# A change to a kernel

A Trainium2 kernel in raw Bass. Each change is traced through the code before it is run; then its result is given, and at the end why.

## The inputs

From the reference program:

~~~python
kernel_name = 'mk_flamingo_gated_d2_seqx_r4_c03db0'
~~~

The reference program's inputs, by name, type and shape:

~~~text
x: float32 [4, 512, 512]
ctx_1024: float32 [4, 512, 256]
g_xattn: float32 [2]
g_ffn: float32 [2]
L0_xattn_in_proj_w: float32 [512, 256]
L0_xattn_conv_w: float32 [512, 4]
L0_xattn_conv_b: float32 [512]
L0_xattn_x_proj_w: float32 [48, 512]
L0_xattn_dt_proj_w: float32 [512, 16]
L0_xattn_dt_proj_b: float32 [512]
L0_xattn_A_log: float32 [512, 16]
L0_xattn_D: float32 [512]
L0_ffn_gate_w: float32 [512, 8]
L0_ffn_w1: float32 [8, 512, 256]
L0_ffn_b1: float32 [8, 256]
L0_ffn_w2: float32 [8, 256, 512]
L0_ffn_b2: float32 [8, 512]
L0_ffn_shared_w1: float32 [512, 512]
L0_ffn_shared_b1: float32 [512]
L0_ffn_shared_w2: float32 [512, 512]
L0_ffn_shared_b2: float32 [512]
L1_xattn_Wq: float32 [128, 256]
L1_xattn_bq: float32 [128]
L1_xattn_Wk: float32 [128, 256]
L1_xattn_bk: float32 [128]
L1_ffn_W1: float32 [2048, 512]
L1_ffn_W2: float32 [512, 2048]
L1_ffn_W3: float32 [2048, 512]
~~~

## The kernel

This version passes the check below. Parts that the changes do not touch are left out, as marked.

~~~python
import itertools
from contextlib import ExitStack
import concourse.bass as bass
from concourse import mybir
F32 = mybir.dt.float32
F16 = mybir.dt.float16
U32 = mybir.dt.uint32
ALU = mybir.AluOpType
ACT = mybir.ActivationFunctionType
AX_X = mybir.AxisListType.X
P = 128
B, L, D = 4, 512, 512
# ... lines 13 to 15 left out
H = 2048
ET, LT, DT, CT = DI // P, L // P, D // P, C // P
HT = (NE * HE + SH) // P
GR = HT // 2
FT = H // P
TT = B * LT
RT = 2 * TT + NE - 1
WS = 64.0
EPS = 1e-5
SLOTS = 8
def scan_block(nc, w, x, ctx_t, x1, xn_rows, b_rows, kept, shared):
# ... lines 27 to 32 left out
    with ExitStack() as stack:
        def sb(name, shape, dt=F32):
            return stack.enter_context(nc.sbuf_tensor("s_" + name, shape, dt))
        def sem(name):
            return stack.enter_context(nc.semaphore("scan_" + name))
# ... lines 38 to 51 left out
        xn = sb("xn", [P, LT, D])
# ... lines 53 to 226 left out
        def _(pool):
            def rstd_of(b):
                pool.wait_ge(stat_done, STATS * (b + 1))
                nc.gpsimd.tensor_scalar(var_eps[:], squares[:], 1.0 / D, EPS, ALU.mult, ALU.add).then_inc(var_done, 1)
# ... lines 231 to 233 left out
                nc.gpsimd.tensor_tensor(shift[:], neg_mean[:], rstd[:], ALU.mult).then_inc(rstd_done, 1)
            def ahead_rstd():
                pool.wait_ge(shared.first_stat, STATS)
                nc.gpsimd.tensor_scalar(ahead[:, 3], ahead[:, 2], 1.0 / D, EPS, ALU.mult, ALU.add).then_inc(shared.first_rstd, 1)
# ... lines 238 to 240 left out
                nc.gpsimd.tensor_tensor(ahead[:, 5], ahead[:, 1], ahead[:, 4], ALU.mult).then_inc(shared.first_rstd, 1)
            def lost_of(b, tiles):
                pool.wait_ge(soft, ET + 2 * b)
                for e in tiles:
                    nc.gpsimd.tensor_tensor(delta[b % 2][:, e, :], sp_y[:, e, :], delta[b % 2][:, e, :], ALU.subtract)\
# ... lines 246 to 256 left out
            def du_of(b, tiles):
                pool.wait_ge(drive_done, unit(b - 1, 0, 0))
                for e in tiles:
                    pool.wait_ge(delta_done, ET * b + e + 1)
                    nc.gpsimd.tensor_tensor(du[b % 2][:, e, :], delta[b % 2][:, e, :], u[:, e, :], ALU.mult).then_inc(du_done, 1)
            def mul_of(b, i):
                pool.wait_ge(sz_done, 2 * (b + 1))
                pool.wait_ge(add_done, added(b, NS - 1, i))
                nc.gpsimd.tensor_tensor(sz[:, i, :], acc[b % 2][:, i, :], sz[:, i, :], ALU.mult).then_inc(mul_done, 1)
            def drive_of(b, n, j):
# ... lines 267 to 271 left out
                nc.gpsimd.tensor_tensor(drive[:, k % RING], du[b % 2][:, 2 * j:2 * j + 2, :],
                                        b_all[:, n, :].unsqueeze(1).broadcast_to([P, 2, L]), ALU.mult).then_inc(drive_done, 1)
# ... lines 274 to 307 left out
        def _(act):
# ... lines 309 to 319 left out
            def proj_of(b):
# ... lines 321 to 324 left out
                nc.scalar.activation(proj[:], work[0][0:64, :], ACT.Copy).then_inc(proj_done, 1)
            def c_of(b):
                act.wait_ge(xproj_done, 2 * b + 2)
                nc.scalar.activation(c_col[:, b % 2], work[1][:, 0:LT * 64].rearrange("p (t c) -> p t c", t=LT), ACT.Copy)\
                    .then_inc(c_done, 1)
            def sum_of(b, tiles):
# ... lines 331 to 334 left out
                for i in tiles:
                    nc.scalar.activation(xn[:, i, :], xs[:, b % 2, i, :], ACT.Copy, accum_out=total[:, i:i + 1]).then_inc(stat_done, 1)
            def mean_of(b):
# ... lines 338 to 340 left out
                nc.scalar.mul(neg_mean[:], total[:], -1.0 / D).then_inc(stat_done, 1)
# ... lines 342 to 347 left out
            def norm_of(b, tiles):
# ... lines 349 to 351 left out
                for i in tiles:
                    nc.scalar.activation(xn[:, i, :], xs[:, b % 2, i, :], ACT.Identity, bias=shift[:, i:i + 1],
                                         scale=rstd[:, i:i + 1]).then_inc(xn_done, 1)
            def ahead_sum(i):
# ... lines 356 to 358 left out
                nc.scalar.activation(shared.xn[:, 0, i, :], kept.x0[:, i, :], ACT.Copy, accum_out=ahead[:, 0, i:i + 1])\
                    .then_inc(shared.first_stat, 1)
            def ahead_mean():
                act.wait_ge(shared.first_stat, LT)
                nc.scalar.mul(ahead[:, 1], ahead[:, 0], -1.0 / D).then_inc(shared.first_stat, 1)
# ... lines 364 to 367 left out
            def ahead_norm(i):
                act.wait_ge(shared.first_rstd, 3)
                nc.scalar.activation(shared.xn[:, 0, i, :], kept.x0[:, i, :], ACT.Identity, bias=ahead[:, 5, i:i + 1],
                                     scale=ahead[:, 4, i:i + 1]).then_inc(shared.first_xn, 1)
# ... lines 372 to 388 left out
            def exp_of(b):
                act.wait_ge(abs_done, ET * (b + 1))
                nc.scalar.activation(sp_y[:], sp_y[:], ACT.Exp, scale=-1.0).then_inc(exp_done, 1)
# ... lines 392 to 404 left out
            def first_exp():
                for e in range(ET):
# ... lines 407 to 410 left out
                    nc.scalar.activation(sp_y[:, e, :], sp_y[:, e, :], ACT.Exp, scale=-1.0).then_inc(exp_done, 1)
            def skip_of(b):
# ... lines 413 to 415 left out
                for e in range(ET):
                    nc.scalar.activation(sp_y[:, e, :], u[:, e, :], ACT.Copy, scale=cols[:, 2, e:e + 1])\
                        .then_inc(skip_done, 1)
            def init_of(b, i):
# ... lines 420 to 423 left out
                nc.scalar.activation(acc[b % 2][:, i, :], turned[g % 2][:], ACT.Copy).then_inc(init_done, 1)
            def scaled_of(b, n):
                if n == 0:
                    act.wait_ge(delta_done, ET * B)
                for i in range(ADDED, LT):
# ... lines 429 to 432 left out
                    nc.scalar.activation(scaled[:, n % 2, i - ADDED, :], turned[g % 2][:], ACT.Copy,
                                         scale=c_col[:, b % 2, i, 48 + n:49 + n]).then_inc(scaled_done, 1)
            def z_of(b, i):
# ... lines 436 to 439 left out
                nc.scalar.activation(sz[:, i, :], turned[g % 2][:], ACT.Copy).then_inc(z_done, 1)
# ... lines 441 to 444 left out
            def decay_of(b, n, j):
# ... lines 446 to 450 left out
                for h in (0, 1):
                    e = 2 * j + h
                    nc.scalar.activation(decay[k % 2][:, h, 1:], delta[b % 2][:, e, 1:], ACT.Exp, scale=a_neg[:, e, n:n + 1])\
                        .then_inc(decay_done, 1)
            for e in range(ET):
                act.wait_ge(inproj_done, e + 1)
                nc.scalar.activation(x_pad[:, e, TAPS - 1:], decay[e // 2][:, e % 2, :], ACT.Copy).then_inc(x_pad_done, 1)
# ... lines 458 to 543 left out
        def _(dve):
            def first_rounded(e):
                dve.wait_ge(exp_done, e + 1)
                nc.vector.tensor_scalar(delta[0][:, e, :], sp_y[:, e, :], 1.0, 1.0, ALU.add, ALU.subtract).then_inc(soft, 1)
# ... lines 548 to 551 left out
            def first_lost(e):
                dve.wait_ge(soft, e + 1)
                nc.vector.tensor_tensor(delta[0][:, e, :], sp_y[:, e, :], delta[0][:, e, :], ALU.subtract).then_inc(lost_done, 1)
# ... lines 555 to 558 left out
            def first_delta(tiles):
# ... lines 560 to 563 left out
                for e in tiles:
                    dve.wait_ge(delta_done, e + 1)
                    nc.vector.tensor_tensor(du[0][:, e, :], delta[0][:, e, :], u[:, e, :], ALU.mult).then_inc(du_done, 1)
            def scan_of(b, n, j):
# ... lines 568 to 576 left out
                nc.vector.tensor_tensor_scan(dst, by, add, 0.0, ALU.mult, ALU.add).then_inc(scan_done, 1)
            def add_of(b, n, tiles):
                if n == 0 and tiles[0] == 0:
                    dve.wait_ge(c_done, b + 1)
                for i in tiles:
# ... lines 582 to 587 left out
                    nc.vector.scalar_tensor_tensor(acc[b % 2][:, i, :], turned[g % 2][:], c_col[:, b % 2, i, 48 + n:49 + n],
                                                   acc[b % 2][:, i, :], ALU.mult, ALU.add).then_inc(add_done, 1)
# ... lines 590 to 594 left out
            def x1_of(b, tiles=range(LT)):
                for i in tiles:
                    dve.wait_ge(mul_done, LT * b + i + 1)
                    nc.vector.scalar_tensor_tensor(xs[:, b % 2, i, :], sz[:, i, :], tanh_g[:, 0:1], xs[:, b % 2, i, :],
                                                   ALU.mult, ALU.add).then_inc(x1_done, 1)
            def last_mul(b, tiles):
                dve.wait_ge(sz_done, 2 * (b + 1))
                for i in tiles:
                    dve.wait_ge(add_done, added(b, NS - 1, i))
                    nc.vector.tensor_tensor(sz[:, i, :], acc[b % 2][:, i, :], sz[:, i, :], ALU.mult).then_inc(mul_done, 1)
            dve.wait_ge(cols_in, 16)
            dve.wait_ge(filled, 4)
            for e in range(ET):
                dve.wait_ge(x_pad_done, e + 1)
                for k in range(TAPS):
                    seen, tap = x_pad[:, e, k:k + L], cols[:, 3 + k, e:e + 1]
                    if k:
                        dve.wait_ge(tap_added, TAPS * e + k)
                        nc.vector.scalar_tensor_tensor(x_conv[:, e, :], seen, tap, x_conv[:, e, :], ALU.mult, ALU.add)\
# ... lines 614 to 617 left out
            for k in range(TAPS):
                for c in range(CT):
                    nc.vector.tensor_tensor(w_tap[:, k, c, :], w_in[:, c, :], tap_rows[:, k, :], ALU.mult).then_inc(taps_done, 1)
# ... lines 621 to 777 left out
class Kept:
    EARLY = 8
    def __init__(self, nc, stack):
        def sb(name, shape, dt=F32):
            return stack.enter_context(nc.sbuf_tensor("kept_" + name, shape, dt))
        self.early_in = stack.enter_context(nc.semaphore("kept_early_in"))
        self.x0 = sb("x0", [P, LT, D])
# ... lines 785 to 792 left out
        self.hada, self.b_qk, self.gates = parts[3:]
    def next_stage(self, w):
        return ((self.ctxs, w["ctx_t"][0].rearrange("(c p) l -> p c l", p=P)), (self.w_q, w["w_q"]), (self.w_k, w["w_k"]),
                (self.b_qk[:, 0:1], w["b_q"]), (self.b_qk[:, 1:2], w["b_k"]), (self.hada, w["hadamard"]),
                (self.gates[:, 0:1], w["g_xattn"][1:2].partition_broadcast(P)),
                (self.gates[:, 1:2], w["g_ffn"][1:2].partition_broadcast(P)))
class Shared:
    CONSTS = 12
    def __init__(self, nc, stack, kept):
        def sb(name, shape, dt=F32):
            return stack.enter_context(nc.sbuf_tensor("shared_" + name, shape, dt))
        def sem(name):
            return stack.enter_context(nc.semaphore("shared_" + name))
        self.rest = sb("rest", [P, B - 1, LT, D])
        self.xn = sb("xn", [P, 2, LT, D])
# ... lines 808 to 811 left out
        sizes = (NE * TT, TT, RT, TT, P, P, DT * NE, HT, 2, D)
# ... lines 813 to 831 left out
def moe_block(nc, w, x1s, xn_rows, expert_out, w_mix, kept, shared):
# ... lines 833 to 841 left out
    MIXC = D // 8
    with ExitStack() as stack:
        def sb(name, shape, dt=F32):
            return stack.enter_context(nc.sbuf_tensor("m_" + name, shape, dt))
        def sem(name):
            return stack.enter_context(nc.semaphore("moe_" + name))
# ... lines 848 to 855 left out
        pick16 = sb("pick16", [GR, GR * P], F16)
        gw = sb("gw", [P, 2, DT * NE], F16)
        bd = sb("bd", [GR, 2, D], F16)
        lower16 = sb("lower16", [P, P], F16)
        ones16 = sb("ones16", [P, P], F16)
        up = sb("up", [P, 2, HT, DT, P], F16)
        dn = sb("dn", [P, 2, HT, D], F16)
        xs = [kept.x0, *(xs_rest[:, b] for b in range(B - 1))]
        lane_hot = xn[:, 0].rearrange("p t d -> p (t d)").bitcast(F16).rearrange("p (k q) -> p k q", q=P)
        reached = xn[:, 1].rearrange("p t d -> p (t d)")[:, 0:2 * TT * RT].rearrange("p (k r) -> p k r", r=RT)
        tile_hot = xn[:, 1].rearrange("p t d -> p (t d)").bitcast(F16)[:, 4 * TT * RT:6 * TT * RT].rearrange("p (k r) -> p k r", r=RT)
# ... lines 867 to 870 left out
        xt = sb("xt", [P, 3, 2, DT, L], F16)
# ... lines 872 to 881 left out
        member16 = sb("member16", [P, NE, TT], F16)
        restart = sb("restart", [P, NE, TT])
        upto = sb("upto", [P, NE, TT])
        upto16 = sb("upto16", [P, NE, TT], F16)
# ... lines 886 to 888 left out
        tiles = sb("tiles", [P, NE])
# ... lines 890 to 901 left out
        h16 = sb("h16", [P, 2, 2, L], F16)
# ... lines 903 to 948 left out
        mix_in = sem("mix_in")
# ... lines 950 to 1016 left out
        def _(pool):
            STAGES = 4
            GROUPS = D // MIXC
            def load_mix(c):
                if c:
                    pool.wait_ge(mixed, 2 * STAGES * c)
                pool.dma_start(mix[:, c % 2], w["w_out"][:, :, c * MIXC:(c + 1) * MIXC]).then_inc(mix_in, 16)
            def mix_stage(c, stage):
                if stage == 0:
                    pool.wait_ge(mix_in, 16 * (c + 1))
# ... lines 1027 to 1033 left out
                for half_of, op in ((0, ALU.add), (1, ALU.subtract)):
                    nc.gpsimd.tensor_tensor(dst[:, :, half_of, :], src[:, :, 0, :], src[:, :, 1, :], op).then_inc(mixed, 1)
            def store_mix(c):
                pool.wait_ge(mixed, 2 * STAGES * (c + 1))
                pool.dma_start(w_mix[:, :, c * MIXC:(c + 1) * MIXC], mix[:, c % 2]).then_inc(mix_out, 16)
# ... lines 1039 to 1076 left out
        def _(act):
            def split_up(k):
                j = ORDER[k]
                act.wait_ge(raw_in[k % 2], 32 * (k // 2 + 1))
                nc.scalar.activation(up[:, 0, 2 * j:2 * j + 2].rearrange("p t c q -> p t (c q)"), raw_up[k % 2], ACT.Copy, scale=WS)\
                    .then_inc(split_hi, 1)
            def split_down(k):
                j = ORDER[k]
                nc.scalar.activation(dn[:, 0, 2 * j:2 * j + 2], raw_dn[:, k % 2], ACT.Copy, scale=WS).then_inc(split_hi, 1)
# ... lines 1086 to 1088 left out
            def turn_hi(b):
                for c in range(DT):
# ... lines 1091 to 1093 left out
                    nc.scalar.activation(xt[:, b % 3, 0, c, :], prep[(USES * b + c) % 2][:], ACT.Copy).then_inc(xT_hi, 1)
            def shared_hi(g):
# ... lines 1096 to 1099 left out
                nc.scalar.activation(hid[:, g % 2, :], bank_up[g % 2][:], ACT.Gelu, bias=b_up[:, h:h + 1], scale=1.0 / WS)\
# ... lines 1101 to 1104 left out
                nc.scalar.activation(h16[:, g % 2, 0, :], hid[:, g % 2, :], ACT.Copy).then_inc(hi_done, 1)
# ... lines 1106 to 1110 left out
            nc.scalar.activation(gw[:, 0, :], small[:], ACT.Copy, scale=WS).then_inc(small_hi, 1)
            nc.scalar.activation(bd[:, 0, :], b_down[:], ACT.Copy, scale=WS).then_inc(small_hi, 1)
            nc.scalar.activation(pick16[:], pick, ACT.Copy).then_inc(small_hi, 1)
            nc.scalar.activation(lower16[:], lower[:], ACT.Copy).then_inc(small_hi, 1)
            split(1)
            for g in range(SHARED):
# ... lines 1117 to 1121 left out
                if g == RANK_AFTER + 1:
                    act.wait_ge(diff_done, 1)
                    nc.scalar.activation(e1[:], diff[:], ACT.Exp, scale=1.0 / WS).then_inc(e1_done, 1)
            def rows_split(t, side):
# ... lines 1126 to 1128 left out
                nc.scalar.activation(xt[:, side, 0, :, 0:P], prep[side][:].rearrange("p (c q) -> p c q", q=P), ACT.Copy)\
                    .then_inc(rows_hi, 1)
            def routed(t, ring, n, e):
# ... lines 1132 to 1137 left out
                for m in (0, 1):
                    ins = nc.scalar.activation(hid[:, side, m * P:(m + 1) * P], bank_up[side][:, m * P:(m + 1) * P], ACT.Gelu,
                                               bias=b_up[:, bass.ds(e[1] * 2 + m, 1)], scale=1.0 / WS)
# ... lines 1141 to 1144 left out
                nc.scalar.activation(h16[:, side, 0, 0:2 * P], hid[:, side, 0:2 * P], ACT.Copy).then_inc(e_hi, 1)
# ... lines 1146 to 1151 left out
        def _(dve):
# ... lines 1153 to 1157 left out
            def split_up(k):
                j = ORDER[k]
                dve.wait_ge(split_hi, 2 * k + 1)
                nc.vector.scalar_tensor_tensor(up[:, 1, 2 * j:2 * j + 2].rearrange("p t c q -> p t (c q)"), raw_up[k % 2], WS,
                                               up[:, 0, 2 * j:2 * j + 2].rearrange("p t c q -> p t (c q)"),
                                               ALU.mult, ALU.subtract).then_inc(split_lo, 1)
            def split_down(k):
                j = ORDER[k]
                dve.wait_ge(split_hi, 2 * k + 2)
                nc.vector.scalar_tensor_tensor(dn[:, 1, 2 * j:2 * j + 2], raw_dn[:, k % 2], WS, dn[:, 0, 2 * j:2 * j + 2],
                                               ALU.mult, ALU.subtract).then_inc(split_lo, 1)
# ... lines 1169 to 1180 left out
            def norm_of(b):
# ... lines 1182 to 1187 left out
                for i in range(LT):
                    t = LT * b + i
                    nc.vector.tensor_scalar(xn[:, b % 2, i, :], xs[b][:, i, :], mv[:, t, 0:1], rstd[:, t:t + 1],
                                            ALU.subtract, ALU.mult).then_inc(xn_done, 1)
            def turn_lo(b):
                for c in range(DT):
                    dve.wait_ge(xT_hi, DT * b + c + 1)
                    nc.vector.tensor_tensor(xt[:, b % 3, 1, c, :], prep[(USES * b + c) % 2][:], xt[:, b % 3, 0, c, :], ALU.subtract)\
# ... lines 1196 to 1208 left out
            def members():
                nc.vector.tensor_tensor(diff[:], top[:, :, 1], top[:, :, 0], ALU.subtract).then_inc(diff_done, 1)
# ... lines 1211 to 1217 left out
                link(nc.vector.tensor_tensor_scan(upto[:].rearrange("p e t -> p (e t)"), restart[:].rearrange("p e t -> p (e t)"),
                                                  member[:].rearrange("p e t -> p (e t)"), 0.0, ALU.mult, ALU.add))
                nc.vector.tensor_copy(upto16[:], upto[:]).then_inc(member_done, 1)
            def places():
# ... lines 1222 to 1227 left out
                link(nc.vector.tensor_tensor_scan(ends[:], restart[:, 0:NE, 1], tiles[:], 0.0, ALU.mult, ALU.add))
                link(nc.vector.tensor_tensor(base[:], ends[:], tiles[:], ALU.subtract))
                link(nc.vector.scalar_tensor_tensor(rank[:], over(base[:], 2, [P, NE, TT]), float(P), rank[:], ALU.mult, ALU.add))
                for k in (0, 1):
                    ins = nc.vector.tensor_tensor(place[:, k], chosen[:, k], rank[:], ALU.mult)
# ... lines 1233 to 1240 left out
            def reach():
# ... lines 1242 to 1248 left out
                link(nc.vector.scalar_tensor_tensor(low[:], high[:], float(-P), slots, ALU.mult, ALU.add))
                link(nc.vector.tensor_scalar_add(low[:], low[:], float(P)))
            def tile_of():
                link(nc.vector.tensor_tensor(reached[:, :, 0:RT - 1], reached[:, :, 0:RT - 1], reached[:, :, 1:RT], ALU.subtract))
                for k in (0, 1):
                    rows = slice(TT * k, TT * (k + 1))
                    nc.vector.tensor_tensor(tile_hot[:, rows], reached[:, rows], over(token_no[:], 2, [P, TT, RT]), ALU.mult)\
# ... lines 1256 to 1265 left out
            def token_gates():
# ... lines 1267 to 1269 left out
                link(nc.vector.tensor_tensor(ge[:, 2, :], e1[:], ge[:, 1, :], ALU.mult))
                nc.vector.tensor_scalar_mul(scaled[:], ge[:, 1:3, :], scale_out[:])
            def shared_lo(g):
                dve.wait_ge(hi_done, g + 1)
                nc.vector.tensor_tensor(h16[:, g % 2, 1, :], hid[:, g % 2, :], h16[:, g % 2, 0, :], ALU.subtract).then_inc(h_done, 1)
            def x1s_of(b):
                dve.wait_ge(down_done, ST * (b + 1))
                for i in range(LT):
                    nc.vector.scalar_tensor_tensor(xs[b][:, i, :], bank_out[i][:], scale_out[:], xs[b][:, i, :],
                                                   ALU.mult, ALU.add).then_inc(x1s_done, 1)
# ... lines 1280 to 1284 left out
            link(nc.vector.tensor_scalar_mul(scale_out[:], tanh_g[:, 0:1], 1.0 / WS))
            dve.wait_ge(small_hi, 2)
            nc.vector.scalar_tensor_tensor(gw[:, 1, :], small[:], WS, gw[:, 0, :], ALU.mult, ALU.subtract).then_inc(small_lo, 1)
            nc.vector.scalar_tensor_tensor(bd[:, 1, :], b_down[:], WS, bd[:, 0, :], ALU.mult, ALU.subtract).then_inc(small_lo, 1)
# ... lines 1289 to 1326 left out
            def rows_split(t, side):
                dve.wait_ge(rows_hi, t + 1)
                nc.vector.tensor_tensor(xt[:, side, 1, :, 0:P], prep[side][:].rearrange("p (c q) -> p c q", q=P),
                                        xt[:, side, 0, :, 0:P], ALU.subtract).then_inc(prep_read, 1)
            def y_of(t, side, n, e):
# ... lines 1332 to 1334 left out
                nc.vector.scalar_tensor_tensor(y[:, side, :], bias, WS, bank_out[side][:], ALU.mult, ALU.add).then_inc(out_free, 1)
            def routed(t, ring, n, e):
# ... lines 1337 to 1342 left out
                nc.vector.tensor_tensor(h16[:, side, 1, 0:2 * P], hid[:, side, 0:2 * P], h16[:, side, 0, 0:2 * P], ALU.subtract)\
# ... lines 1344 to 1350 left out
        def _(pe):
# ... lines 1352 to 1362 left out
            def logits(b):
# ... lines 1364 to 1366 left out
                for i in range(LT):
                    n = 0
                    for c in range(DT):
                        for xh, wh in ((0, 0), (0, 1), (1, 0)):
                            mm = nc.tensor.matmul(dst[:, i * NE:(i + 1) * NE], xt[:, b % 3, xh, c, i * P:(i + 1) * P],
# ... lines 1372 to 1389 left out
            def shared_up(g):
# ... lines 1391 to 1397 left out
                for c in range(DT):
                    for wh, xh in ((0, 0), (0, 1), (1, 0)):
                        mm = nc.tensor.matmul(bank_up[g % 2][:], up[:, wh, NE * 2 + g % ST, c, :], xt[:, b % 3, xh, c, :],
# ... lines 1401 to 1403 left out
            def shared_down(g):
                b = g // ST
                if g % ST == 0:
# ... lines 1407 to 1410 left out
                    for i in range(LT):
                        for hl in (0, 1):
                            nc.tensor.matmul(bank_out[i][:], pick16[:, NE * P:(NE + 1) * P], bd[:, hl, :], start=(hl == 0), stop=False)
# ... lines 1414 to 1444 left out
            def up_products(side, e):
                for m in (0, 1):
                    n = 0
                    for c in range(DT):
                        for wh, xh in ((0, 0), (0, 1), (1, 0)):
                            wt = up[:, wh, bass.ds(e * 2 + m, 1), c, :].rearrange("p o q -> p (o q)")
                            yield bank_up[side][:, m * P:(m + 1) * P], wt, xt[:, side, xh, c, 0:P], n == 0, n == 3 * DT - 1
# ... lines 1452 to 1477 left out
                if downs:
                    product(*downs[-1]).then_inc(e_down, 1)
            def last_down(t, side, e):
                pe.wait_ge(e_lo, t + 1)
                pe.wait_ge(out_free, t + 1)
                for args in down_products(side, e):
                    mm = product(*args)
                mm.then_inc(e_down, 1)
            pe.wait_ge(tables_done, 1)
            pe.wait_ge(split_lo, 2 * len(ORDER))
            pe.wait_ge(gelu_done, SHARED)
            rows_turn(0, 0, 0)
            last = tiles_of(pe, routed, mybir.EngineType.PE)
            for t in (RT - 2, RT - 1):
                last_down(t, t % 2, last[t - RT + 2])
def ffn_block(nc, w, ctx_t, x1s, expert_out, w_mix, out, kept):
    FIRST_AT = dict(experts=2, norm2=3, qk=3, energy=4, exp=6, xq=6, probT=8, product=10, norm3=11, xT=13)
# ... lines 1495 to 1501 stand in the diff
            return stack.enter_context(nc.sbuf_tensor("f_" + name, shape, dt))
        def sem(name):
            return stack.enter_context(nc.semaphore("ffn_" + name))
        ident, hada, gates, w_q, w_k, b_qk, ctxs = kept.ident, kept.hada, kept.gates, kept.w_q, kept.w_k, kept.b_qk, kept.ctxs
        where, gate = kept.where, kept.gate
        tanh_g = sb("tanh_g", [P, 2])
        scale_x = sb("scale_x", [P, 1])
# ... lines 1509 to 1515 stand in the diff
        qk = sb("qk", [P, 2, L])
        xs = [kept.x0, sb("xs", [P, LT, D])]
        xn = sb("xn", [P, LT, D])
        stat = sb("stat", [P, LT, 6])
        mv = sb("mv", [P, LT, 2])
        var_eps = sb("var_eps", [P, LT])
        rstd = sb("rstd", [P, LT])
        neg_max = sb("neg_max", [P, LT])
        total = sb("total", [P, LT])
        inv = sb("inv", [P, LT])
        energy = sb("energy", [P, LT, L])
        prob = sb("prob", [P, LT, L])
        probT = sb("probT", [P, 2, LT, L], F16)
# ... lines 1529 to 1534 stand in the diff
        bank_g = stack.enter_context(nc.psum_tensor("ffn_g", [P, 512], F32))
        bank_u = stack.enter_context(nc.psum_tensor("ffn_u", [P, 512], F32))
        prep = [stack.enter_context(nc.psum_tensor(f"ffn_prep{i}", [P, 512], F32)) for i in range(2)]
        bank_out = [stack.enter_context(nc.psum_tensor(f"ffn_out{i}", [P, 512], F32)) for i in range(LT)]
        x_in = [sem("x_in_even"), sem("x_in_odd")]
        ctx_in = sem("ctx_in")
        inv_done = sem("inv_done")
# ... lines 1542 to 1548 stand in the diff
        split_hi = sem("split_hi")
        split_lo = sem("split_lo")
        half_set = sem("half_set")
        tanh_done = sem("tanh_done")
        var_done = sem("var_done")
        rstd_done = sem("rstd_done")
        xn_done = sem("xn_done")
        filled = [sem("filled0"), sem("filled1")]
        qk_done = sem("qk_done")
        max_done = sem("max_done")
        energy_done = sem("energy_done")
        exp_done = sem("exp_done")
        prob_done = sem("prob_done")
        xq_hi = sem("xq_hi")
        xq_done = sem("xq_done")
        probT_hi = sem("probT_hi")
        probT_done = sem("probT_done")
        x3_done = sem("x3_done")
# ... lines 1567 to 1614 left out
            return n + 1 if n < 1 else n + LT
        def mix_bank(t):
            return prep[t % 2]
        def two(t, first):
            return (2 * (t - first), 2 * (t - first) + 1) if first <= t <= first + 1 else ()
        @block.sync
        def _(sp):
            def load(b):
                sp.wait_ge(filled[1], USES * (b - 1) + K // 2 + 1)
                sp.dma_start(ctxs, ctx_t[b].rearrange("(c p) l -> p c l", p=P)).then_inc(ctx_in, 16)
                if b >= 2:
                    sp.wait_ge(out_sent[b % 2], 16 * (b // 2))
                sp.dma_start(xs[b % 2][:], x1s[b].rearrange("(t p) d -> p t d", p=P)).then_inc(x_in[b % 2], 16)
            def raw_of(t):
                if t >= 2:
                    sp.wait_ge(split_hi, 2 * (t - 1))
                    sp.wait_ge(split_lo, 2 * (t - 1))
                sp.dma_start(raw[:, t % 2, 0], w["w_gate"][:, t, :]).then_inc(raw_in[t % 2], 16)
# ... lines 1633 to 1651 stand in the diff
            mix_of((14, 15))
            for t in range(6, FT):
                raw_of(t)
            for b in range(B):
                if 2 <= b + 1 < B:
                    load(b + 1)
                if b + 1 < B:
                    sp.wait_ge(out_done, LT * (b + 1))
                    sp.dma_start(out[b].rearrange("(t p) d -> p t d", p=P), xs[b % 2][:]).then_inc(out_sent[b % 2], 16)
            for i in range(LT):
                sp.wait_ge(out_done, LT * (B - 1) + i + 1)
                sp.dma_start(out[B - 1, i * P:(i + 1) * P], xs[(B - 1) % 2][:, i, :]).then_inc(out_sent[(B - 1) % 2], 16)
            sp.wait_ge(out_sent[0], 16 * (B // 2))
            sp.wait_ge(out_sent[1], 16 * (B // 2 - 1 + LT))
        @block.gpsimd
        def _(pool):
            nc.gpsimd.memset(half[:], -0.5).then_inc(half_set, 1)
            pool.wait_ge(half_set, 1)
            for n in range(2 * B):
                if n % 2 == 0:
                    b = n // 2
                    if b:
                        full(pool, XT + 3, b - 1)
                        pool.wait_ge(x3_done, LT * b)
                    for i in range(LT):
                        t = LT * b + i
                        for k, dst in enumerate((xn, second)):
                            pool.indirect_dma_start(dst[:, i, :], None, expert_out.rearrange("t p d -> (t p) d"),
                                                    bass.IndirectOffsetOnAxis(where[:, k, t:t + 1], 0)).then_inc(y_in[i], 16)
                if n == 1:
                    for i in range(LT):
                        pool.wait_ge(var_done, i + 2)
                        nc.gpsimd.tensor_tensor(rstd[:, i:i + 1], var_eps[:, i:i + 1], half[:, i:i + 1], ALU.pow).then_inc(rstd_done, 1)
                else:
                    pool.wait_ge(var_done, norms(n))
                    nc.gpsimd.tensor_tensor(rstd[:], var_eps[:], half[:], ALU.pow).then_inc(rstd_done, 1)
        @block.scalar
        def _(act):
            def split(t):
# ... lines 1691 to 1696 stand in the diff
                    nc.scalar.activation(wo[:, 0, t, :], mix_bank(t)[:], ACT.Copy, scale=MIX).then_inc(mix_hi, 1)
            def qk_of(b):
                if b:
                    full(act, ENERGY + 3, b - 1)
                full(act, Q, b)
                nc.scalar.activation(qk[:, 0, :], bank(Q, b)[:], ACT.Identity, bias=b_qk[:, 0:1]).then_inc(qk_done, 1)
                full(act, K, b)
                nc.scalar.activation(qk[:, 1, :], bank(K, b)[:], ACT.Identity, bias=b_qk[:, 1:2]).then_inc(qk_done, 1)
            def copy_energy(b, tiles):
                for i in tiles:
                    full(act, ENERGY + i, b)
                    if b >= 2 and i == 0:
                        act.wait_ge(exp_done, LT * b)
                    nc.scalar.activation(energy[:, i, :], bank(ENERGY + i, b)[:], ACT.Copy).then_inc(energy_done, 1)
            def exp_of(b):
                for i in range(LT):
                    act.wait_ge(max_done, LT * b + i + 1)
                    if b and i == 0:
# ... lines 1715 to 1717 left out
            def normalise_first():
                for i in range(LT):
                    act.wait_ge(inv_done, i + 1)
                    nc.scalar.activation(prob[:, i, :], prob[:, i, :], ACT.Copy, scale=inv[:, i:i + 1]).then_inc(prob_done, 1)
            def copy_xq(b, tiles):
                for c in tiles:
# ... lines 1724 to 1726 left out
                    nc.scalar.activation(xq[:, 0, c, :], bank(XQ + c, b)[:], ACT.Copy).then_inc(xq_hi, 1)
            def copy_probT(b, tiles):
                for c in tiles:
                    full(act, PROBT + c, b)
                    if b and c == 0:
                        act.wait_ge(x3_done, LT * b)
                    nc.scalar.activation(probT[:, 0, c, :], bank(PROBT + c, b)[:], ACT.Copy, scale=PROBS).then_inc(probT_hi, 1)
            def turn_hi(b, tiles):
                for c in tiles:
                    full(act, XT + c, b)
                    if b >= 2 and c == 0:
                        act.wait_ge(down_done, FT * (b - 1))
                    nc.scalar.activation(xt[:, b % 2, 0, c, :], bank(XT + c, b)[:], ACT.Copy).then_inc(xT_hi, 1)
            def tile(t, side, b, first):
                act.wait_ge(g_done, t + (FT * b + 1))
                if not first:
                    act.wait_ge(hid_done, t + (FT * b - 1))
# ... lines 1744 to 1755 stand in the diff
                at = LATER_AT if b else FIRST_AT
# ... lines 1757 to 1765 stand in the diff
                            qk_of(b + 1)
                        copy_energy(b + 1, two(t, at["energy"]))
                        if t == at["exp"]:
                            exp_of(b + 1)
                        copy_xq(b + 1, two(t, at["xq"]))
                        copy_probT(b + 1, two(t, at["probT"]))
                        turn_hi(b + 1, two(t, at["xT"]))
        @block.vector
        def _(dve):
            links = [0]
            def link(ins):
                links[0] += 1
                ins.then_inc(chain, 1)
                dve.wait_ge(chain, links[0])
            def split(t):
                dve.wait_ge(split_hi, 2 * t + 2)
# ... lines 1782 to 1787 stand in the diff
                    nc.vector.scalar_tensor_tensor(wo[:, 1, t, :], mix_bank(t)[:], MIX, wo[:, 0, t, :], ALU.mult, ALU.subtract)\
                        .then_inc(mix_lo, 1)
            def add_expert(b, i):
                t = LT * b + i
                dve.wait_ge(y_in[i], 32 * (b + 1))
                link(nc.vector.scalar_tensor_tensor(xs[b % 2][:, i, :], xn[:, i, :], gate[:, 0, t:t + 1], xs[b % 2][:, i, :],
                                                    ALU.mult, ALU.add))
                nc.vector.scalar_tensor_tensor(xs[b % 2][:, i, :], second[:, i, :], gate[:, 1, t:t + 1], xs[b % 2][:, i, :],
                                               ALU.mult, ALU.add).then_inc(x2_done, 1)
            def add_experts(b):
                dve.wait_ge(x_in[b % 2], 16 * ((b + 1) // 2))
                for i in range(LT):
                    add_expert(b, i)
            def stats_of(b, ready, target, i):
                dve.wait_ge(ready, target)
                return nc.vector.bn_stats(stat[:, i, :], xs[b % 2][:, i, :])
            def variance(ins):
                link(ins)
# ... lines 1806 to 1809 left out
            def norm_of(n, b):
# ... lines 1811 to 1814 left out
                for i in range(LT):
                    nc.vector.tensor_scalar(xn[:, i, :], xs[b % 2][:, i, :], mv[:, i, 0:1], rstd[:, i:i + 1],
                                            ALU.subtract, ALU.mult).then_inc(xn_done, 1)
            def norm_tile(i):
                dve.wait_ge(rstd_done, i + 2)
                nc.vector.tensor_scalar(xn[:, i, :], xs[0][:, i, :], mv[:, i, 0:1], rstd[:, i:i + 1],
                                        ALU.subtract, ALU.mult).then_inc(xn_done, 1)
# ... lines 1822 to 1843 left out
            def xq_lo(b, tiles):
                for c in tiles:
                    dve.wait_ge(xq_hi, DT * b + c + 1)
                    nc.vector.tensor_tensor(xq[:, 1, c, :], bank(XQ + c, b)[:], xq[:, 0, c, :], ALU.subtract).then_inc(xq_done, 1)
            def probT_lo(b, tiles):
                for c in tiles:
                    dve.wait_ge(probT_hi, LT * b + c + 1)
                    nc.vector.scalar_tensor_tensor(probT[:, 1, c, :], bank(PROBT + c, b)[:], PROBS, probT[:, 0, c, :],
                                                   ALU.mult, ALU.subtract).then_inc(probT_done, 1)
            def x3_of(b, tiles):
                for i in tiles:
                    full(dve, PRODUCT + i, b)
                    nc.vector.scalar_tensor_tensor(xs[b % 2][:, i, :], bank(PRODUCT + i, b)[:], scale_x[:], xs[b % 2][:, i, :],
                                                   ALU.mult, ALU.add).then_inc(x3_done, 1)
            def turn_lo(b, tiles):
                for c in tiles:
                    dve.wait_ge(xT_hi, DT * b + c + 1)
                    nc.vector.tensor_tensor(xt[:, b % 2, 1, c, :], bank(XT + c, b)[:], xt[:, b % 2, 0, c, :], ALU.subtract)\
                        .then_inc(xT_lo, 1)
            def tile(t, side, b, first):
                dve.wait_ge(silu_done, t + (FT * b + 1))
                dve.wait_ge(u_done, t + (FT * b + 1))
                nc.vector.scalar_tensor_tensor(hid[:, side, :], bank_u[:], 1.0 / WS, sg[:, side, :], ALU.mult, ALU.mult).then_inc(hid_done, 1)
# ... lines 1867 to 1871 left out
                nc.vector.tensor_tensor(h16[:, side, 1, :], hid[:, side, :], h16[:, side, 0, :], ALU.subtract).then_inc(h_done, 1)
            def out_of(b):
                dve.wait_ge(down_done, FT * (b + 1))
                for i in range(LT):
                    nc.vector.scalar_tensor_tensor(xs[b % 2][:, i, :], bank_out[i][:], scale_out[:], xs[b % 2][:, i, :],
                                                   ALU.mult, ALU.add).then_inc(out_done, 1)
            dve.wait_ge(tanh_done, 1)
            nc.vector.tensor_scalar_mul(scale_out[:], tanh_g[:, 1:2], 1.0 / WS)
            nc.vector.tensor_scalar_mul(scale_x[:], tanh_g[:, 0:1], 1.0 / PROBS)
            for i in range(LT):
                add_expert(0, i)
                ins = stats_of(0, x2_done, i + 1, i)
                if i < LT - 1:
                    max_of(0, (i,))
            variance(ins)
            max_of(0, (LT - 1,))
            norm_of(0, 0)
            inverse_first()
# ... lines 1890 to 1895 stand in the diff
                link(stats_of(0, x3_done, i + 1, i))
                link(nc.vector.bn_aggr(mv[:, i, :], stat[:, i, :]))
                nc.vector.tensor_scalar_add(var_eps[:, i:i + 1], mv[:, i, 1:2], EPS).then_inc(var_done, 1)
                if i:
                    norm_tile(i - 1)
            norm_tile(LT - 1)
            turn_lo(0, range(DT))
            mix((0, 1))
            for b in range(B):
                at = LATER_AT if b else FIRST_AT
# ... lines 1906 to 1914 stand in the diff
                            add_experts(b + 1)
                        if t == at["norm2"]:
                            stats_and_norm(2 * b + 2, b + 1, x2_done, LT * (b + 2))
                        max_of(b + 1, two(t, at["energy"]))
                        if t == at["exp"]:
                            normalise(b + 1)
                        xq_lo(b + 1, two(t, at["xq"]))
                        probT_lo(b + 1, two(t, at["probT"]))
                        x3_of(b + 1, two(t, at["product"]))
                        if t == at["norm3"]:
                            stats_and_norm(2 * b + 3, b + 1, x3_done, LT * (b + 2))
                        turn_lo(b + 1, two(t, at["xT"]))
                out_of(b)
        @block.tensor
        def _(pe):
            def fill(mm, use):
                mm.then_inc(filled[use % 2], 1)
            def queries(b):
# ... lines 1933 to 1961 left out
            def turn_prob(b, tiles):
                for c in tiles:
                    pe.wait_ge(prob_done, LT * (b + 1))
                    empty(pe, PROBT + c, b)
                    for i in range(LT):
                        mm = nc.tensor.transpose(bank(PROBT + c, b)[:, i * P:(i + 1) * P], prob[:, i, c * P:(c + 1) * P], ident)
                    fill(mm, PROBT + c)
            def product(b, tiles):
                for i in tiles:
                    pe.wait_ge(xq_done, DT * (b + 1))
                    pe.wait_ge(probT_done, LT * (b + 1))
                    empty(pe, PRODUCT + i, b)
                    n = 0
                    for c in range(DT):
                        for xh, ph in ((0, 0), (0, 1), (1, 0)):
                            mm = nc.tensor.matmul(bank(PRODUCT + i, b)[:], xq[:, xh, c, i * P:(i + 1) * P], probT[:, ph, c, :],
                                                  start=(n == 0), stop=(n == 3 * DT - 1))
                            n += 1
# ... lines 1980 to 1991 stand in the diff
                if b == 0:
                    pe.wait_ge(split_lo, 2 * (t + 1))
                if not first:
                    pe.wait_ge(hid_done, t + FT * b)
                for weight, dst, done in ((wg, bank_g, g_done), (wl, bank_u, u_done)):
                    n = 0
                    for c in range(DT):
                        if first:
                            pe.wait_ge(xT_lo, c + 1)
                        for wh, xh in ((0, 0), (0, 1), (1, 0)):
                            mm = nc.tensor.matmul(dst[:], at(weight[:, wh, :, c, :], t), xt[:, b % 2, xh, c, :],
                                                  start=(n == 0), stop=(n == 3 * DT - 1))
                            n += 1
                    mm.then_inc(done, 1)
            def tile_down(t, side, b, first=False, last=False):
                pe.wait_ge(h_done, t + (FT * b + 1))
                for i in range(LT):
# ... lines 2009 to 2020 left out
            for b in range(B):
# ... lines 2022 to 2024 left out
                for t in range(FT + 1):
                    if t < FT:
                        tile_up(t, b, first=b == 0 and t == 0)
                    if b == 0:
                        mix(MIX_UP.get(t, ()))
# ... lines 2030 to 2035 left out
                    if b == 0:
                        mix(MIX_DOWN.get(t, ()))
# ... lines 2038 to 2045 left out
def layout(a):
    import numpy as np
    def tiles(m, p=P):
# ... lines 2049 to 2064 left out
    return {
# ... lines 2066 to 2077 left out
        "w_down": np.ascontiguousarray(down.reshape(HT, P, D).transpose(1, 0, 2)),
        "b_up": col(np.concatenate([a["L0_ffn_b1"].reshape(-1), a["L0_ffn_shared_b1"]])),
        "b_down": np.concatenate([a["L0_ffn_b2"], a["L0_ffn_shared_b2"][None], zeros(1, D)]),
# ... lines 2081 to 2094 left out
def program(nc, w, out):
    x1 = nc.dram_tensor("x1_scratch", [B, L, D], F32, kind="Internal").ap()
    x1s = nc.dram_tensor("x1s_scratch", [B, L, D], F32, kind="Internal").ap()
    xn_rows = nc.dram_tensor("xn_scratch", [B * L, D], F32, kind="Internal").ap()
    expert_out = nc.dram_tensor("expert_out_scratch", [RT, P, D], F32, kind="Internal").ap()
    b_rows = nc.dram_tensor("b_rows_scratch", [B, NS, L], F32, kind="Internal").ap()
    w_mix = nc.dram_tensor("w_mix_scratch", [P, FT, D], F32, kind="Internal").ap()
    with ExitStack() as stack:
        kept = Kept(nc, stack)
        with ExitStack() as first:
            shared = Shared(nc, first, kept)
            scan_block(nc, w, w["x"], w["ctx_t"], x1, xn_rows, b_rows, kept, shared)
            moe_block(nc, w, x1s, xn_rows, expert_out, w_mix, kept, shared)
        ffn_block(nc, w, w["ctx_t"], x1s, expert_out, w_mix, out, kept)
def kernel(**inputs):
# ... lines 2110 to 2115 left out
    out = nc.dram_tensor("out", [B, L, D], F32, kind="ExternalOutput").ap()
# ... lines 2117 to 2119 left out
~~~

## The check

Each version is built for the chip and then run in the instruction-level simulator with its race detector on. The run must end, and the outputs must be finite and agree with the reference within bounds. A version can fail by a data race, a semaphore race, a deadlock, NaN or inf, wrong values, a read of memory that it has not written, or a refusal by the build. The simulator fills memory that was never written with NaN and refuses most reads of bytes that still belong to an earlier tile. The race detector takes semaphore waits and drains, with what follows from them, as order. Queue order serves between TensorE's matmuls and transposes, except in the row-tile case below; on another engine it does not order a compute instruction's write after an earlier compute instruction's read, whatever the distance. It also counts as data races, when nothing orders them, two engines on one PSUM bank and 32-partition quadrant, reads included; two matmuls from different row tiles of one tiling mode into one bank and quadrant; and two Pool instructions in which different Q7 cores both read or both write the same 16 partitions, the cores being counted from each operand's start partition. A wait on an engine's compute instruction covers its earlier compute instructions. Most reads of SBUF or PSUM bytes last written under another tensor's name are refused, padding included.

## Change 1, to the kernel above

~~~diff
--- before.py
+++ after.py
@@ -1495,7 +1495,7 @@
     LATER_AT = dict(experts=0, norm2=1, qk=1, energy=2, exp=4, xq=5, probT=7, product=9, norm3=10, xT=12)
     MIX_UP, MIX_DOWN = {0: (2, 3), 1: (4, 5), 2: (8, 9), 3: (12, 13)}, {1: (6, 7), 2: (10, 11), 3: (14, 15)}
     PROBS = 4096.0
-    MIX = WS * float(H) ** -0.5
+    MIX = float(H) ** -0.5
     USES = 11
     with ExitStack() as stack:
         def sb(name, shape, dt=F32):
@@ -1509,7 +1509,8 @@
         scale_out = sb("scale_out", [P, 1])
         half = sb("half", [P, LT])
         raw = sb("raw", [P, 2, 2, DT * P])
-        raw_mix = sb("raw_mix", [P, 4, D])
+        raw_mix = sb("raw_mix", [P, 2, D])
+        mix16 = sb("mix16", [P, 2, 2, D], F16)
         wg = sb("wg", [P, 2, FT, DT, P], F16)
         wl = sb("wl", [P, 2, FT, DT, P], F16)
         wo = sb("wo", [P, 2, FT, D], F16)
@@ -1529,6 +1530,7 @@
         second = sb("second", [P, LT, D])
         xq = second[:].rearrange("p i d -> p (i d)").bitcast(F16).rearrange("p (h c l) -> p h c l", h=2, c=DT)
         xt = sb("xt", [P, 2, 2, DT, L], F16)
+        hada16 = xt[:, 1, 0, 0, 0:P]
         sg = sb("sg", [P, 2, L])
         hid = sb("hid", [P, 2, L])
         h16 = sb("h16", [P, 2, 2, L], F16)
@@ -1542,7 +1544,10 @@
         y_in = [sem(f"y_in{i}") for i in range(LT)]
         x2_done = sem("x2_done")
         raw_in = [sem("raw_in_even"), sem("raw_in_odd")]
-        mix_in = [sem(f"mix_in{i}") for i in range(4)]
+        mix_in = [sem(f"mix_in{i}") for i in range(2)]
+        raw_hi = sem("raw_hi")
+        raw_lo = sem("raw_lo")
+        hada_done = sem("hada_done")
         mix_done = sem("mix_done")
         mix_hi = sem("mix_hi")
         mix_lo = sem("mix_lo")
@@ -1633,19 +1638,20 @@
                 sp.dma_start(raw[:, t % 2, 1], w["w_lin"][:, t, :]).then_inc(raw_in[t % 2], 16)
             def mix_of(tiles):
                 for t in tiles:
-                    if t >= LT:
-                        sp.wait_ge(mix_done, t - LT + 1)
-                    sp.dma_start(raw_mix[:, t % 4], w_mix[:, t, :]).then_inc(mix_in[t % 4], 16)
+                    if t >= 2:
+                        sp.wait_ge(raw_lo, t - 1)
+                    sp.dma_start(raw_mix[:, t % 2], w_mix[:, t, :]).then_inc(mix_in[t % 2], 16)
             for i in range(LT):
                 sp.wait_ge(y_in[i], 32)
             raw_of(0)
-            mix_of(range(LT))
+            mix_of((0, 1))
             raw_of(1)
+            mix_of((2, 3))
             raw_of(2)
-            mix_of((4, 5, 6, 7))
             load(1)
+            mix_of((4, 5))
             raw_of(3)
-            mix_of((8, 9))
+            mix_of((6, 7, 8, 9))
             raw_of(4)
             mix_of((10, 11, 12, 13))
             raw_of(5)
@@ -1691,6 +1697,12 @@
                 act.wait_ge(raw_in[t % 2], 32 * (t // 2 + 1))
                 nc.scalar.activation(wg[:, 0, t].rearrange("p c q -> p (c q)"), raw[:, t % 2, 0], ACT.Copy, scale=WS).then_inc(split_hi, 1)
                 nc.scalar.activation(wl[:, 0, t].rearrange("p c q -> p (c q)"), raw[:, t % 2, 1], ACT.Copy, scale=WS).then_inc(split_hi, 1)
+            def halve(tiles):
+                for t in tiles:
+                    act.wait_ge(mix_in[t % 2], 16 * (t // 2 + 1))
+                    if t >= 2:
+                        act.wait_ge(mix_done, t - 1)
+                    nc.scalar.activation(mix16[:, t % 2, 0], raw_mix[:, t % 2], ACT.Copy, scale=WS).then_inc(raw_hi, 1)
             def mix(tiles):
                 for t in tiles:
                     act.wait_ge(mix_done, t + 1)
@@ -1744,12 +1756,14 @@
                 nc.scalar.activation(sg[:, side, :], bank_g[:], ACT.Silu, scale=1.0 / WS).then_inc(silu_done, 1)
             act.wait_ge(kept.early_in, 16 * kept.EARLY)
             nc.scalar.activation(tanh_g[:], gates, ACT.Tanh).then_inc(tanh_done, 1)
+            nc.scalar.activation(hada16, hada, ACT.Copy).then_inc(hada_done, 1)
             qk_of(0)
             exp_of(0)
             split(0)
             normalise_first()
             copy_xq(0, range(DT))
             copy_probT(0, range(LT))
+            halve((0, 1))
             mix((0, 1))
             turn_hi(0, range(DT))
             for b in range(B):
@@ -1757,9 +1771,12 @@
                 for t in range(FT):
                     if b == 0 and t + 1 < FT:
                         split(t + 1)
+                    if b == 0:
+                        halve(MIX_UP.get(t, ()))
                     tile(t, t % 2, b, b == 0 and t < 2)
                     if b == 0:
                         mix(MIX_UP.get(t, ()))
+                        halve(MIX_DOWN.get(t, ()))
                         mix(MIX_DOWN.get(t, ()))
                     if b + 1 < B:
                         if t == at["qk"]:
@@ -1782,6 +1799,11 @@
                 for n, dst in enumerate((wg, wl)):
                     nc.vector.scalar_tensor_tensor(dst[:, 1, t].rearrange("p c q -> p (c q)"), raw[:, t % 2, n], WS,
                                                    dst[:, 0, t].rearrange("p c q -> p (c q)"), ALU.mult, ALU.subtract).then_inc(split_lo, 1)
+            def halve(tiles):
+                for t in tiles:
+                    dve.wait_ge(raw_hi, t + 1)
+                    nc.vector.scalar_tensor_tensor(mix16[:, t % 2, 1], raw_mix[:, t % 2], WS, mix16[:, t % 2, 0],
+                                                   ALU.mult, ALU.subtract).then_inc(raw_lo, 1)
             def mix(tiles):
                 for t in tiles:
                     dve.wait_ge(mix_hi, t + 1)
@@ -1890,6 +1912,7 @@
             split(0)
             xq_lo(0, range(DT))
             probT_lo(0, range(LT))
+            halve((0, 1))
             full(dve, XQ + 3, 0)
             for i in range(LT):
                 x3_of(0, (i,))
@@ -1906,9 +1929,12 @@
                 for t in range(FT):
                     if b == 0 and t + 1 < FT:
                         split(t + 1)
+                    if b == 0:
+                        halve(MIX_UP.get(t, ()))
                     tile(t, t % 2, b, b == 0 and t < 2)
                     if b == 0:
                         mix(MIX_UP.get(t, ()))
+                        halve(MIX_DOWN.get(t, ()))
                         mix(MIX_DOWN.get(t, ()))
                     if b + 1 < B:
                         if t == at["experts"]:
@@ -1980,12 +2006,16 @@
                     fill(mm, PRODUCT + i)
             def mix(tiles):
                 for t in tiles:
-                    pe.wait_ge(mix_in[t % 4], 16 * (t // 4 + 1))
+                    if t == 0:
+                        pe.wait_ge(hada_done, 1)
+                    pe.wait_ge(raw_lo, t + 1)
                     if t < 2:
                         pe.wait_ge(x3_done, t + 1)
                     else:
                         pe.wait_ge(mix_lo, t - 1)
-                    nc.tensor.matmul(mix_bank(t)[:], hada, raw_mix[:, t % 4], start=True, stop=True).then_inc(mix_done, 1)
+                    for hl in (0, 1):
+                        mm = nc.tensor.matmul(mix_bank(t)[:], hada16, mix16[:, t % 2, hl], start=(hl == 0), stop=(hl == 1))
+                    mm.then_inc(mix_done, 1)
             def at(m, t):
                 return m[:, t] if isinstance(t, int) else m[:, bass.ds(t, 1)].rearrange("p o n -> p (o n)")
             def tile_up(t, b, first=False):
~~~

### Trace

1. Hunks in order.
 - `MIX` loses the factor WS = 64.
 - `raw_mix` goes from 4 slots to 2. `mix16` [P, 2 slots, hi/lo, 512] F16 is new.
 - `hada16` is a view of `xt[:, 1, 0, 0, 0:P]`.
 - `mix_in` goes from 4 semaphores to 2. `raw_hi`, `raw_lo` and `hada_done` are new.
 - `mix_of` waits on `raw_lo` instead of `mix_done`, and the SP order of `mix_of`, `raw_of` and `load(1)` is rearranged.
 - ACT gains `halve` (hi), the `hada16` copy and calls to `halve`.
 - DVE gains `halve` (lo) and its calls.
 - PE `mix` becomes two F16 matmuls on `hada16` and `mix16`.

2. Space. `raw_mix` shrinks from 8192 to 4096 bytes per partition. `mix16` adds 2·2·512·2 = 4096. The net change is zero, and `hada16` costs nothing. One more semaphore in total is small.

3. Values. The old path was fp32 `hada.T @ raw` times WS·H^-0.5. The new operand is hi = fp16(64·raw) and lo = 64·raw − hi, their products are summed in one bank, and ACT and DVE multiply by H^-0.5. The factor 64 survives once. Is `hada` exact in fp16? The file applies the whole H^-0.5 afterwards, and 2048 = 16 (four pool stages) · 128, so the matrix is consistent with entries ±1, which fp16 holds. Its fill line is not printed. The hi/lo pair keeps about 22 bits, and `wo` is split to fp16 hi/lo afterwards anyway. The scale agrees.

4. Operands. Stationary `hada16` and moving `mix16[:, t % 2, hl]` are both F16, [128,128] and [128,512]; the output is 512 fp32, one bank. `start=(hl == 0)` clears and overwrites, and the second matmul accumulates. The Trainium skill's PSUM page says a `first_mm` matmul clears the bits of its bank and quadrants and a following one adds where they are set, so the pair is sound. DVE's two SBUF inputs begin at partition 0. All legal.

5. `hada16`: who writes it before its first read? ACT copies `hada` after `act.wait_ge(kept.early_in, 16 * kept.EARLY)`. EARLY is 8 and `next_stage` lists exactly 8 loads, `self.hada` included. PE waits `hada_done` at t == 0, ahead of tiles 0 to 15. The bytes are written under the name of `xt`, the tensor through which PE reads them.

6. Can `xt` side 1 be overwritten while `hada16` is in use? b = 0 writes side 0 only. `turn_hi(1, ...)` starts at t = 13, per `FIRST_AT` xT=13, and has no `down_done` wait, since b < 2. It does wait `full(act, XT + c, b)`, a fill by a PE transpose. PE's last `mix`, tiles 14 and 15, runs at t = 3. The transpose fills for b = 1 need x that is normalised after DVE's `norm3` at t = 11. Matmuls complete in program order, per the skill's TensorE page, so that fill covers the reads of `hada16`. The exact PE call is left out, but it cannot precede the data it transposes.

7. Slot reuse, by numbers.
 - t = 0: DMA into slot 0, `mix_in[0]` = 16; ACT waits 16 and gives `raw_hi` 1; DVE waits 1 and gives `raw_lo` 1; PE waits 1 and gives `mix_done` 1.
 - t = 2: SP waits `raw_lo` ≥ 1, so DVE has read raw 0, and through `raw_hi` so has ACT. `mix_in[0]` reaches 32, and ACT waits 16·2. ACT also waits `mix_done` ≥ 1 before writing `mix16[:, 0, 0]`, so PE has read both halves of tile 0. DVE's overwrite of `mix16[:, 0, 1]` waits `raw_hi` ≥ 3, which follows that same ACT wait.
 - t = 9: SP waits `raw_lo` ≥ 8, ACT `mix_in[1]` ≥ 80 and `mix_done` ≥ 8.
 - t = 15: `raw_lo` ≥ 14, `mix_in[1]` ≥ 128, `mix_done` ≥ 14.
 Could two DMAs share a `mix_in` count? The second is issued only after `raw_lo`, which follows ACT's wait for the first, so the increments are ordered.

8. PSUM. `mix_bank(t)` for t ≥ 2 is rewritten after `mix_lo` ≥ t − 1, which covers DVE's read of tile t − 2 and, through `mix_hi`, ACT's. ACT reads after `mix_done`, now attached to the second matmul. The first two trips keep `x3_done`. No overlap of engines on a bank arises.

9. Deadlock before the loop. SP order: raw 0, mix 0–1, raw 1, mix 2–3, raw 2, load 1, mix 4–5, raw 3, mix 6–9, raw 4, mix 10–13, raw 5, mix 14–15. ACT's `halve((0, 1))` needs only the first DMAs, and it follows `copy_probT(0)`. DVE's `halve((0, 1))` follows `probT_lo` and needs `raw_hi` 1, 2; nothing ACT does up to there needs DVE's later `x3_of`. PE `mix` 0 and 1 need `raw_lo` and `x3_done`, both then produced. PE's call site for tiles 0, 1 is left out but unaltered.

10. Loop t = 0. ACT `split(1)` uses raw 1, issued ahead of mix 2–3. `halve((2, 3))` needs mix DMAs 2, 3 (`raw_lo` 1, 2, done) and `mix_done` 1, 2 (done before the loop). It stands ahead of `tile(0)`, and needs nothing from that tile. DVE `halve` answers with `raw_lo` 3, 4. PE `tile_up(0)` and then `mix` 2, 3 need `mix_lo` 1, 2 from DVE's pre-loop `mix`.

11. t = 1. t = 1. `split(2)` needs raw 2, which awaited split 0 and stands behind mix 2–3 (`raw_lo` 1, 2, done). `halve((4, 5))` needs mix 4, 5 (SP: `raw_lo` 3, 4 from t = 0), standing after `load(1)`, whose `filled[1]` wait is met by the early K fill. `halve((6, 7))` comes after `mix((4, 5))` on ACT and DVE: SP's mix 6, 7 need `raw_lo` 5, 6 (done) and raw 3, which needs split 1 (done); ACT needs `mix_done` 5, 6, which its own `mix` already awaited. PE `mix` 6 and 7 find `mix_lo` 5, 6. The cycle does not form.

12. t = 2: split 3 uses raw 3; `halve((8, 9))` needs SP's `raw_lo` 7, 8 and `mix_done` 7, 8 from t = 1. `halve((10, 11))` needs raw 4 issued first, which awaits split 2, done. t = 3: split 4 has raw 4; tiles 12, 13 need `raw_lo` 11, 12; raw 5 awaits split 3; tiles 14, 15 need `raw_lo` 13, 14. At t = 4 split 5 has raw 5. All advance.

13. Weighing. No fault was found on any schedule. The riskiest access is `hada16` inside `xt` side 1, closed by `full(act, XT + c, b)` before `turn_hi(1, ...)`. Next is the two-slot handshake, closed by `act.wait_ge(mix_done, t - 1)` and `sp.wait_ge(raw_lo, t - 1)`. The forecast is that the version will pass, with what residual doubt there is on unprinted lines.

Verdict before the run: it passes the check (chance of passing: 88 in 100).

### Result

The version passed the check. It also gave the right result on a Trainium2 chip.

## Why change 1 passed

A near version deadlocked:

~~~text
DeadlockException: Deadlock detected!
simulate(): machine quiescent with 25 timeline(s) still parked — deadlock:
  core 0 I-10236: parked on SemWait { wait: SyncWait { sync_type: semaphore, id: 214, ant_name: Some("ffn_raw_lo"), wait_mode: sem_ge_imm, wait_value: Some(1), wait_reg: None }, receive_overhead_ns: 12 }
  core 0 I-8221: parked on SemWait { wait: SyncWait { sync_type: semaphore, id: 214, ant_name: Some("ffn_raw_lo"), wait_mode: sem_ge_imm, wait_value: Some(1), wait_reg: None }, receive_overhead_ns: 0 }
[cut]
~~~

From that version to this one:

~~~diff
--- before.py
+++ after.py
@@ -1652,13 +1652,11 @@
             mix_of((4, 5))
             raw_of(3)
-            mix_of((6, 7))
+            mix_of((6, 7, 8, 9))
             raw_of(4)
-            mix_of((8, 9))
+            mix_of((10, 11, 12, 13))
             raw_of(5)
-            mix_of((10, 11))
+            mix_of((14, 15))
             for t in range(6, FT):
                 raw_of(t)
-                if t in (6, 7):
-                    mix_of((2 * t, 2 * t + 1))
             for b in range(B):
                 if 2 <= b + 1 < B:
@@ -1776,8 +1774,8 @@
                     if b == 0:
                         halve(MIX_UP.get(t, ()))
-                        halve(MIX_DOWN.get(t, ()))
                     tile(t, t % 2, b, b == 0 and t < 2)
                     if b == 0:
                         mix(MIX_UP.get(t, ()))
+                        halve(MIX_DOWN.get(t, ()))
                         mix(MIX_DOWN.get(t, ()))
                     if b + 1 < B:
@@ -1915,4 +1913,5 @@
             xq_lo(0, range(DT))
             probT_lo(0, range(LT))
+            halve((0, 1))
             full(dve, XQ + 3, 0)
             for i in range(LT):
@@ -1925,5 +1924,4 @@
             norm_tile(LT - 1)
             turn_lo(0, range(DT))
-            halve((0, 1))
             mix((0, 1))
             for b in range(B):
@@ -1934,8 +1932,8 @@
                     if b == 0:
                         halve(MIX_UP.get(t, ()))
-                        halve(MIX_DOWN.get(t, ()))
                     tile(t, t % 2, b, b == 0 and t < 2)
                     if b == 0:
                         mix(MIX_UP.get(t, ()))
+                        halve(MIX_DOWN.get(t, ()))
                         mix(MIX_DOWN.get(t, ()))
                     if b + 1 < B:
~~~

The pre-loop handshake for tiles 0 and 1 could most easily have broken. In the passing version DVE runs `halve((0, 1))` after `probT_lo(0, range(LT))`, before the `x3_of` loop and before `turn_lo(0, range(DT))`. `raw_lo` therefore reaches 2 with no need of the later transposes.

The near version put that call after `turn_lo(0, range(DT))`. The printed lines then form a cycle. DVE in `turn_lo` waits for `xT_hi`. ACT raises `xT_hi` in `turn_hi(0, ...)`, which stands behind its `mix((0, 1))` and so behind `act.wait_ge(mix_done, t + 1)`. PE raises `mix_done` only after `pe.wait_ge(raw_lo, t + 1)`, and `raw_lo` comes from the DVE `halve` behind `turn_lo`.

The message agrees: two instructions are parked on `ffn_raw_lo` with wait value 1, so no increment had come. They are likely PE at tile 0 and SP at tile 2, where `sp.wait_ge(raw_lo, t - 1)` also asks for 1. The message does not name their engines.

The deciding rule comes from the code: each engine issues its waits in order, so the call that feeds `raw_lo` must precede any DVE wait that depends on it.

The trace in hindsight. The forecast was right. Step 9 decided it: it placed DVE's `halve((0, 1))` after `probT_lo` and found that nothing ACT does up to there needs DVE's later `x3_of`. It did not name ACT's `mix((0, 1))` ahead of `turn_hi(0, ...)`, a link in the cycle that a place behind `turn_lo` forms. The recounts hold: 4096 bytes removed and added, eight early loads, and at t = 15 waits of 14, 128 and 14. Step 3 rested on a guess about the entries of `hada`, whose values are not printed; the passing run settles the values. Steps 6, 9 and 11 leaned on left-out PE lines; the run settles that no deadlock or race was found there, and the chip gave the right result.

To carry over. When a change adds a producer stage to a cross-engine handshake, list every wait that stands ahead of the new increment on its own engine and follow each one through the other engines' issue order, checking that none leads back to that increment.
